# A change to a kernel

A Trainium2 kernel in raw Bass. Each change is traced through the code before it is run; then its result is given, and at the end why.

## The inputs

The reference program's inputs, by name, type and shape:

~~~text
L0_attn_x: float32 [4, 1024, 128]
L0_attn_wq: float32 [128, 128]
L0_attn_wk: float32 [128, 128]
L0_attn_wv: float32 [128, 128]
L0_attn_wo: float32 [128, 128]
L0_attn_bo: float32 [128]
L0_attn_cw1: float32 [16, 32, 1]
L0_attn_cb1: float32 [16, 32]
L0_attn_cw2: float32 [16, 32, 32]
L0_attn_cb2: float32 [16, 32]
L0_attn_cw3: float32 [16, 1, 32]
L0_attn_cb3: float32 [16, 1]
L0_ffn_router_w: float32 [8, 128]
L0_ffn_w1: float32 [8, 128, 512]
L0_ffn_b1: float32 [8, 512]
L0_ffn_w2: float32 [8, 512, 128]
L0_ffn_b2: float32 [8, 128]
L1_attn_Wqkv: float32 [384, 128]
L1_attn_Wout: float32 [128, 128]
L1_attn_alpha: float32 [16, 4]
L1_attn_beta: float32 [16, 4]
L1_ffn_Wqkv: float32 [6, 128, 3072]
L1_ffn_q_scale: float32 [6, 64]
L1_ffn_k_scale: float32 [6, 64]
L1_ffn_Wo: float32 [6, 1024, 128]
L1_ffn_ln_g: float32 [6, 128]
L1_ffn_ln_b: float32 [6, 128]
L1_ffn_W1: float32 [6, 128, 682]
L1_ffn_b1: float32 [6, 682]
L1_ffn_W2: float32 [6, 341, 128]
L1_ffn_b2: float32 [6, 128]
~~~

## The kernel

This version passes the check below. Parts that the changes do not touch are left out, as marked.

~~~python
from contextlib import ExitStack, contextmanager
import numpy as np
import concourse.bass as bass
from concourse import mybir
F32 = mybir.dt.float32
BF16 = mybir.dt.bfloat16
I32 = mybir.dt.int32
ALU = mybir.AluOpType
ACT = mybir.ActivationFunctionType
AX = mybir.AxisListType
P = 128
D = 128
BATCH = 4
SEQ = 1024
NT = BATCH * SEQ // P
TB = SEQ // P
@contextmanager
def stage_semaphores(nc, prefix):
    taken = []
    def sem(name):
        taken.append(nc.alloc_semaphore(name=f"{prefix}_{name}"))
        return taken[-1]
# ... lines 23 to 25 left out
def layernorm_rows(nc, name, src, dst, const, residual=False, first=None, last=None):
    with ExitStack() as ctx:
        sem = ctx.enter_context(stage_semaphores(nc, name))
# ... lines 29 to 76 left out
def local_attention_stage(nc, y_all, const, dram):
    H, DH, WIN = 16, 8, 7
    PAD = WIN // 2
    WH = WIN * H
    with ExitStack() as ctx:
        def sb(name, shape, dt=F32):
            return ctx.enter_context(nc.sbuf_tensor("a_" + name, shape, dt))
        sem = ctx.enter_context(stage_semaphores(nc, "a"))
        ident = const["ident"]
# ... lines 86 to 94 left out
        kt = sb("kt", [P, SEQ + 2 * PAD])
# ... lines 96 to 123 left out
        xin_ready, xt_turned, xt_ready, q_done, qkv_ready, prod_ready, prod_used, sc_done = (
            sem(s) for s in ("xin_ready", "xt_turned", "xt_ready", "q_done", "qkv_ready", "prod_ready", "prod_used", "sc_done"))
        sc_ready, sub_ready, exp_ready, fw_ready, fw_turned, fwt_ready, spread_done, out_done, stored = (
            sem(s) for s in ("sc_ready", "sub_ready", "exp_ready", "fw_ready", "fw_turned", "fwt_ready", "spread_done", "out_done", "stored"))
        conn_dram = nc.dram_tensor("a_conn_scratch", (WIN, H), F32, kind="Internal").ap()
        with nc.Block() as block:
# ... lines 130 to 147 left out
            def _(eng):
                eng.wait_ge(w_in, 16 * W_DMAS)
                with eng.Fori(0, BATCH) as b:
# ... lines 151 to 159 left out
                    for w in range(WIN):
                        eng.wait_ge(prod_ready, b * 2 * WIN + w + 1)
                        for t in range(TB):
                            mm = eng.matmul(pa[:, t // 4, (t % 4) * WH + w * H:(t % 4) * WH + (w + 1) * H],
                                            prod[w % 2][:, t * P:(t + 1) * P], head_sum[:, :], start=True, stop=True,
                                            skip_group_check=True)
# ... lines 166 to 172 left out
                    for w in range(WIN + 1):
# ... lines 174 to 180 left out
                        if w >= 1:
                            eng.wait_ge(prod_ready, b * 2 * WIN + WIN + w)
                            for t in range(TB):
                                mm = eng.matmul(pd[:, t // 4, (t % 4) * P:(t % 4 + 1) * P], prod[w % 2][:, t * P:(t + 1) * P],
                                                wo[:, :], start=(w == 1 and t % 4 == 0), stop=(w == WIN),
                                                skip_group_check=True)
                            mm.then_inc(prod_used, 1)
                    eng.sem_inc(out_done, 1)
            @block.scalar
            def _(eng):
# ... lines 191 to 196 left out
                with eng.Fori(0, BATCH) as b:
                    eng.wait_ge(xt_turned, b + 1)
                    eng.activation(xt[:, :], pa[:].rearrange("p a b -> p (a b)"), ACT.Copy).then_inc(xt_ready, 1)
                    for k, (dst, ps) in enumerate(((qt[:, :], pb), (kt[:, PAD:PAD + SEQ], pc), (vt[:, PAD:PAD + SEQ], pd))):
                        eng.wait_ge(q_done, 3 * b + k + 1)
                        eng.activation(dst, ps[:].rearrange("p a b -> p (a b)"), ACT.Copy,
                                       scale=(float(1.0 / np.float32(np.sqrt(DH))) if k == 0 else 1.0)).then_inc(qkv_ready, 1)
# ... lines 204 to 208 left out
                    eng.activation(sc[:], sc[:], ACT.Exp).then_inc(exp_ready, 1)
                    eng.wait_ge(fw_turned, b + 1)
                    eng.activation(fwt[:, :], pb[0:WH].rearrange("p a b -> p (a b)"), ACT.Copy).then_inc(fwt_ready, 1)
            @block.vector
            def _(eng):
# ... lines 214 to 225 left out
                eng.tensor_tensor(h2[:], h2[:], cb2[:, :].unsqueeze(1).broadcast_to((H, WIN, 32)), ALU.add).then_inc(h_ready, 1)
# ... lines 227 to 241 left out
                eng.tensor_scalar(conn[:, :], conn[:, :], crec[:, 0:1], None, ALU.mult).then_inc(conn_ready, 1)
# ... lines 243 to 247 left out
                with eng.Fori(0, BATCH) as b:
                    rows = y_all[:, bass.ds(b * TB, TB), :]
                    eng.tensor_copy(xin[:], rows).then_inc(xin_ready, 1)
                    for w in range(WIN):
# ... lines 252 to 255 left out
                        eng.tensor_tensor(prod[w % 2][:, :], qt[:, :], kt[:, w:w + SEQ], ALU.mult).then_inc(prod_ready, 1)
# ... lines 257 to 260 left out
                    eng.tensor_tensor(sc[:], sc[:], smax[:].unsqueeze(2).broadcast_to((P, TB, WIN, H)), ALU.subtract).then_inc(sub_ready, 1)
                    eng.wait_ge(exp_ready, b + 1)
# ... lines 263 to 272 left out
                    eng.tensor_tensor(fw[:], fw[:], rec[:].unsqueeze(2).broadcast_to((P, TB, WIN, H)), ALU.mult).then_inc(fw_ready, 1)
                    for w in range(WIN):
# ... lines 275 to 279 left out
                        eng.tensor_tensor(prod[(w + 1) % 2][:, :], (pa, pc)[w % 2][:].rearrange("p a b -> p (a b)"),
                                          vt[:, w:w + SEQ], ALU.mult).then_inc(prod_ready, 1)
# ... lines 282 to 285 left out
def experts_stage(nc, y_all, const, dram):
# ... lines 287 to 289 left out
    with ExitStack() as ctx:
        def sb(name, shape, dt=F32):
            return ctx.enter_context(nc.sbuf_tensor("b_" + name, shape, dt))
        sem = ctx.enter_context(stage_semaphores(nc, "b"))
        ident = const["ident"]
        router = sb("router", [P, E])
        ones = sb("ones", [P, P])
        before = sb("before", [P, P])
# ... lines 298 to 323 left out
        py = [ctx.enter_context(nc.psum_tensor(f"b_py{k}", [P, 4, D], F32)) for k in range(2)]
        pm = [ctx.enter_context(nc.psum_tensor(f"b_pm{k}", [P, 512], F32)) for k in range(2)]
        c_in, ones_ready, xin_ready, turned, xt_ready, routed, logit_ready = (
            sem(s) for s in ("c_in", "ones_ready", "xin_ready", "turned", "xt_ready", "routed", "logit_ready"))
        sub_ready, exp_ready, count_ready, total_ready, eq_ready, rank_ready, ranks_read = (
            sem(s) for s in ("sub_ready", "exp_ready", "count_ready", "total_ready", "eq_ready", "rank_ready", "ranks_read"))
        w_in = [sem("w_in0"), sem("w_in1")]
        expert_used, h_done, gelu_done, y_done, part_done = (
            sem(s) for s in ("expert_used", "h_done", "gelu_done", "y_done", "part_done"))
# ... lines 333 to 337 left out
        with nc.Block() as block:
            @block.sync
            def _(eng):
                eng.dma_start(router[:, :], dram["b_router"]).then_inc(c_in, 16)
                eng.dma_start(before[:, :], dram["b_before"]).then_inc(c_in, 16)
                def step(b, e, m, u, n):
# ... lines 344 to 348 left out
                    eng.dma_start(b2[u][:, :], dram["L0_ffn_b2"][one].broadcast_to((P, D))).then_inc(w_in[u], 16)
# ... lines 350 to 359 left out
            def _(eng):
                eng.wait_ge(c_in, 32)
                with eng.Fori(0, NT // 2) as pair:
                    for u in range(2):
                        n = pair * 2 + u
                        eng.wait_ge(xin_ready, n + 1)
                        eng.wait_ge(xt_ready, pair * 2)
                        eng.transpose(pm[u][:, 0:P], xin[u][:, :], ident[:, :]).then_inc(turned, 1)
                eng.wait_ge(xt_ready, NT)
                for n in range(NT):
                    mm = eng.matmul(ph[0][:, n * E:(n + 1) * E], xt[:, n * P:(n + 1) * P], router[:, :], start=True, stop=True,
                                    skip_group_check=True)
# ... lines 372 to 381 left out
                eng.matmul(ph[2][:, 0:NT * E], ones[:, :], flat, start=True, stop=True).then_inc(rank_ready, 1)
# ... lines 383 to 400 left out
            def _(eng):
                with eng.Fori(0, NT // 2) as pair:
                    for u in range(2):
                        n = pair * 2 + u
                        eng.wait_ge(turned, n + 1)
                        eng.activation(xt[:, bass.ds(n * P, P)], pm[u][:, 0:P], ACT.Copy).then_inc(xt_ready, 1)
                eng.wait_ge(routed, 1)
                eng.activation(score[:].rearrange("p b e t -> p b t e"), ph[0][:, 0:NT * E].rearrange("p (b t e) -> p b t e", b=BATCH, t=TB),
                               ACT.Copy).then_inc(logit_ready, 1)
                eng.wait_ge(sub_ready, 1)
                eng.activation(score[:], score[:], ACT.Exp).then_inc(exp_ready, 1)
# ... lines 412 to 420 left out
            def _(eng):
                with eng.Fori(0, NT // 2) as pair:
                    for u in range(2):
                        n = pair * 2 + u
                        eng.wait_ge(turned, pair * 2)
# ... lines 426 to 432 left out
                eng.wait_ge(exp_ready, 1)
# ... lines 434 to 444 left out
                with eng.Fori(0, 30) as k:
# ... lines 446 to 449 left out
                    eng.tensor_reduce(count[:, :], above[:], AX.X, ALU.add).then_inc(count_ready, 1)
# ... lines 451 to 460 left out
                eng.tensor_reduce(count[:, :], above[:], AX.X, ALU.add).then_inc(count_ready, 1)
# ... lines 462 to 482 left out
                def step(b, e, m, u, n):
                    eng.wait_ge(w_in[u], (n + 1) * (16 * W_DMAS))
                    for half in range(2):
                        tiles = slice(4 * half, 4 * half + 4)
                        eng.wait_ge(y_done, m * 2 + half + 1)
                        eng.tensor_tensor(part[:, tiles, :], py[half][:], b2[u][:, :].unsqueeze(1).broadcast_to((P, 4, D)), ALU.add).then_inc(part_done, 1)
# ... lines 489 to 495 left out
                    eng.sem_inc(expert_used, 1)
                pairs(eng, step)
def fourier_attention_stage(nc, y_all, const, dram):
    H, DH = 16, 8
# ... lines 500 to 504 left out
    with ExitStack() as ctx:
        def sb(name, shape, dt=F32):
            return ctx.enter_context(nc.sbuf_tensor("c_" + name, shape, dt))
        sem = ctx.enter_context(stage_semaphores(nc, "c"))
        ident = const["ident"]
# ... lines 510 to 533 left out
        on = sb("on", [P, TB, D])
# ... lines 535 to 551 left out
        c_in, zeroed, f_done, f_ready, parts_ready, out_dram_done, placed = (
            sem(s) for s in ("c_in", "zeroed", "f_done", "f_ready", "parts_ready", "out_dram_done", "placed"))
        xin_ready, turned, xt_ready, qkv_done, qkv_ready, hi_ready = (
            sem(s) for s in ("xin_ready", "turned", "xt_ready", "qkv_done", "qkv_ready", "hi_ready"))
        s1_ready, mx_done, negm_ready, m_turned, m_ready, m_out, m_in = (
            sem(s) for s in ("s1_ready", "mx_done", "negm_ready", "m_turned", "m_ready", "m_out", "m_in"))
        vg_ready, s2_ready, exp_done, pv_done, o_read, o_turned, on_ready = (
            sem(s) for s in ("vg_ready", "s2_ready", "exp_done", "pv_done", "o_read", "o_turned", "on_ready"))
        on_turned, ont_ready, out_done, batch_done = (
            sem(s) for s in ("on_turned", "ont_ready", "out_done", "batch_done"))
# ... lines 562 to 568 left out
        with nc.Block() as block:
            @block.sync
            def _(eng):
# ... lines 572 to 574 left out
                for r in range(PARTS):
                    eng.dma_start(qp[ROWS + 8 * r:ROWS + 8 * r + 8, :, :],
                                  dram["c_query_basis"][Q_PART[r]].unsqueeze(1).broadcast_to((8, H, SEQ))).then_inc(c_in, 16)
# ... lines 578 to 581 left out
                for r in range(PARTS):
                    eng.dma_start(kp[ROWS + 8 * r:ROWS + 8 * r + 8, :, :],
                                  k_dram[K_PART[r]].rearrange("(h d) t -> d h t", d=DH)).then_inc(placed, 16)
                eng.wait_ge(placed, 16 * PARTS)
                with eng.Fori(0, BATCH) as b:
# ... lines 587 to 591 left out
                    for r in range(PARTS):
                        eng.dma_start(qp[8 * r:8 * r + 8, :, :], q_dram[Q_PART[r]].rearrange("(h d) t -> d h t", d=DH)).then_inc(placed, 16)
                        eng.dma_start(kp[8 * r:8 * r + 8, :, :], k_dram[K_PART[r]].rearrange("(h d) t -> d h t", d=DH)).then_inc(placed, 16)
# ... lines 595 to 603 left out
            def _(eng):
                eng.memset(vg[:], 0.0)
                eng.memset(ve[:], 1.0)
                eng.drain().then_inc(zeroed, 1)
            @block.tensor
            def _(eng):
# ... lines 610 to 614 left out
                with eng.Fori(0, BATCH) as b:
# ... lines 616 to 630 left out
                    def body(g, G, maxima):
                        live = g is not None
                        for c in range(max(N1 if maxima else 0, N2 + LAG if live else 0)):
                            if maxima and c < N1:
# ... lines 635 to 641 left out
                                eng.matmul(ps[:, bank, 0:nk], qp[0:FEAT, bass.ds(head, 1), qt * P:(qt + 1) * P].rearrange("p a q -> p (a q)"),
                                           kp[0:FEAT, bass.ds(head, 1), k0:k0 + nk].rearrange("p a q -> p (a q)"),
                                           start=not diag, stop=True, skip_group_check=True).then_inc(s1_ready, 1)
# ... lines 645 to 671 left out
                        if live:
                            for blk in range(2):
# ... lines 674 to 678 left out
                                mm.then_inc(o_turned, 1)
                        if maxima:
# ... lines 681 to 683 left out
                            eng.transpose(ps[0:GROUP * TB, MB, 0:P], negm[:, :], ident[:, :]).then_inc(m_turned, 1)
# ... lines 685 to 698 left out
            def _(eng):
                eng.wait_ge(f_done, 1)
                eng.activation(kf[:, :], flat(ps[:, 0:2, :]), ACT.Copy).then_inc(f_ready, 1)
                eng.drain()
                eng.activation(kparts[:, 0, :], kf[:, :], ACT.Copy).then_inc(hi_ready, 1)
                eng.wait_ge(zeroed, 1)
                with eng.Fori(0, BATCH) as b:
                    eng.wait_ge(turned, b + 1)
                    eng.activation(xt[:, :], flat(ps[:, 0:2, :]), ACT.Copy).then_inc(xt_ready, 1)
                    for k, (dst, parts) in enumerate(((qf, qparts), (kf, kparts))):
# ... lines 709 to 712 left out
                        eng.activation(dst[:, :], flat(ps[:, 2 + 2 * k:4 + 2 * k, :]), ACT.Copy,
                                       scale=(float(DH) ** -0.5 if k == 0 else 1.0)).then_inc(qkv_ready, 1)
                        eng.drain()
                        eng.activation(parts[:, 0, :], dst[:, :], ACT.Copy).then_inc(hi_ready, 1)
# ... lines 717 to 721 left out
                    def body(g, G, maxima):
                        if g is not None:
                            eng.wait_ge(pv_done, G * N2)
                            eng.activation(vg[:, :, :, 0:DH + 1].rearrange("p t h d -> p t h d"),
                                           ve[:, :, bass.ds(g * GROUP, GROUP), :], ACT.Copy).then_inc(vg_ready, 1)
# ... lines 727 to 734 left out
                    eng.activation(ont[:, :], flat(ps[:, 0:2, :]), ACT.Copy).then_inc(ont_ready, 1)
            @block.vector
            def _(eng):
# ... lines 738 to 745 left out
                eng.sem_inc(parts_ready, 1)
                with eng.Fori(0, BATCH) as b:
# ... lines 748 to 751 left out
                    eng.sem_inc(parts_ready, 1)
                    def body(g, G, maxima):
                        live = g is not None
                        for c in range(max(N1 if maxima else 0, N2 + LAG if live else 0)):
                            if maxima and c < N1:
                                hh, (qt, k0, nk, diag) = c // len(S1), S1[c % len(S1)]
                                eng.wait_ge(s1_ready, (G + 1) * N1 + c + 1)
                                eng.tensor_reduce(mx[:, hh, qt, k0 // 512:k0 // 512 + 1], ps[:, S1B[c % 2], 0:nk], AX.X, ALU.max).then_inc(mx_done, 1)
# ... lines 760 to 763 left out
                        if live:
                            for blk in range(2):
                                eng.wait_ge(o_turned, 2 * G + blk + 1)
# ... lines 767 to 772 left out
                        if maxima:
# ... lines 774 to 777 left out
                            eng.tensor_scalar(negm[:, :].rearrange("p (h t) -> p h t", t=TB), mx[:, :, :, 0], -1.0, None, ALU.mult).then_inc(negm_ready, 1)
# ... lines 779 to 791 left out
def local_transformer_stage(nc, xw, const, dram):
    LAYERS, HEADS, DH, WIN = 6, 16, 64, 32
    INNER = HEADS * DH
# ... lines 795 to 797 left out
    with ExitStack() as ctx:
        def sb(name, shape, dt=F32):
            return ctx.enter_context(nc.sbuf_tensor("d_" + name, shape, dt))
        sem = ctx.enter_context(stage_semaphores(nc, "d"))
        ident, neg_half = const["ident"], const["neg_half"]
# ... lines 803 to 809 left out
        qk_scale_rows = sb("qk_scale_rows", [P, 2, 2, DH])
        rot_base = sb("rot_base", [P, 2, 2, TB, DH])
        rot = sb("rot", [P, 2, 2, TB, DH])
# ... lines 813 to 819 left out
        qk_raw = sb("qk_raw", [P, 2, HEADS, DH])
        qk_sq = sb("qk_sq", [P, 2, HEADS, DH])
        qk_part = [sb(f"qk_part{p}", [P, 2, HEADS, DH]) for p in range(2)]
        qk_swap = sb("qk_swap", [P, 2, HEADS, DH])
        sq_sum = sb("sq_sum", [P, 2 * HEADS])
# ... lines 825 to 842 stand in the diff
        last_a = sb("last_a", [P, 1])
        last_f = sb("last_f", [P, 1])
        stats = sb("stats", [P, 6])
        mv = sb("mv", [P, 2])
        var_eps = sb("var_eps", [P, 1])
# ... lines 848 to 852 left out
        lin = sb("lin", [P, FF])
        hid = sb("hid", [P, FF])
        hid_t = sb("hid_t", [P, 3, P])
        ysum = sb("ysum", [P, D])
# ... lines 857 to 862 stand in the diff
        begun, xn0, lnv0, lnr0 = sem("begun"), sem("xn0"), sem("lnv0"), sem("lnr0")
        xin_ready, tx_ready, xs_ready = sem("xin_ready"), sem("tx_ready"), sem("xs_ready")
        qk_ready, v_ready, t_ready, sq_ready = sem("qk_ready"), sem("v_ready"), sem("t_ready"), sem("sq_ready")
# ... lines 866 to 873 stand in the diff
        hid_ready, f5_ready, hidt_ready, w2_ready, y_done = (
            sem("hid_ready"), sem("f5_ready"), sem("hidt_ready"), sem("w2_ready"), sem("y_done"))
        layer_end = {e: sem("end_" + e) for e in ("pe", "act", "dve", "pool", "sp")}
        def end_layer(eng, who, ended):
            eng.drain()
            eng.sem_inc(layer_end[who], 1)
            eng.wait_ge(tab_in, 64)
# ... lines 881 to 896 stand in the diff
        with nc.Block() as block:
            @block.sync
            def _(eng):
                for dst, src in ((rot_base, "rot_base"), (mask, "d_mask"), (ident_b, "ident_b"), (keep, "d_keep")):
                    eng.dma_start(dst[:], dram[src]).then_inc(tab_in, 16)
                def load_qkv(layer):
                    eng.dma_start(wqkv[:, :], dram["L1_ffn_Wqkv"][bass.ds(layer - 1, 1)].rearrange("l d n -> (l d) n")).then_inc(wqkv_in, 16)
                def load_others(layer):
                    one = bass.ds(layer - 1, 1)
                    eng.dma_start(qk_scale_rows[:].rearrange("p a b d -> p (a b d)"),
                                  dram["d_qk_scale"][one].broadcast_to((P, 4 * DH))).then_inc(scale_in, 16)
                    eng.dma_start(wo[:, :, :], dram["L1_ffn_Wo"][one].rearrange("l (c p) n -> p (l c) n", p=P)).then_inc(w_in, 16)
                    eng.dma_start(w1[:, :], dram["L1_ffn_W1"][one].rearrange("l d n -> (l d) n")).then_inc(w_in, 16)
                    eng.dma_start(w2[:, 0:2, :], dram["L1_ffn_W2"][one, 0:256].rearrange("l (c p) n -> p (l c) n", p=P)).then_inc(w_in, 16)
                    eng.dma_start(w2[0:FF - 256, 2, :], dram["L1_ffn_W2"][one, 256:FF].rearrange("l p n -> (l p) n")).then_inc(w_in, 16)
                    eng.dma_start(b1_rows[:, :], dram["L1_ffn_b1"][one].broadcast_to((P, 2 * FF))).then_inc(w_in, 16)
# ... lines 913 to 925 stand in the diff
                def slot(l, i, n, p, live):
                    a, s, f, g = live(0), live(1), live(2), live(3)
                    def qk(c):
                        if c == 0:
                            eng.wait_ge(xs_ready, n + 1)
                            if s:
                                eng.wait_ge(qk_evac, 4 * n)
                            if f:
                                eng.wait_ge(v_evac, 2 * (n - 1))
                        elif c == 1 and f:
                            eng.wait_ge(t_evac, 4 * (n - 1))
                        elif c == 3:
                            eng.wait_ge(qk_evac, 4 * n + 1)
                        eng.matmul(ring[c % 3][:, :], xs_a[p][:, :], wqkv[:, c * 512:(c + 1) * 512],
                                   start=True, stop=True).then_inc(qk_ready, 1)
                    def turn(c):
                        if c == 0:
# ... lines 943 to 945 left out
                            elif f:
                                eng.wait_ge(t_evac, 4 * (n - 1))
                                eng.wait_ge(v_evac, 2 * (n - 1))
# ... lines 949 to 962 left out
                    def score_pair(j):
                        if j == 0:
# ... lines 965 to 968 left out
                            for odd in range(2):
                                eng.matmul(sp[:, odd, :, :], ident_b[:, :],
                                           mask[:, bass.ds((i + TB - 1) % TB, 1), :].broadcast_to((P, 8, 2 * WIN)),
                                           start=True, stop=False, skip_group_check=True)
                        for odd in range(2):
                            r = 64 * odd
                            for w in range(4):
                                mm = eng.matmul(sp[32 * w:32 * w + 32, odd, j, :], qt[r:r + 64, j, 32 * w:32 * w + 32],
                                                kt[1 - p][r:r + 64, j, 32 * w:32 * w + 64],
                                                start=False, stop=True, skip_group_check=True, tile_position=(r, 32 * w))
# ... lines 979 to 982 left out
                    if first(i):
                        eng.wait_ge(wqkv_in, 16 * (l + 1))
                        eng.wait_ge(tab_in, 64)
                        eng.wait_ge(xin_ready, n + 1)
                        eng.transpose(small[:, TX, :], xin[0][:, :], ident[:, :]).then_inc(tx_ready, 1)
# ... lines 988 to 1001 stand in the diff
                        eng.wait_ge(x1_ready, n - 2)
                        eng.transpose(small[:, F13, :], x1[:, :], ident[:, :]).then_inc(f1_ready, 1)
                    if a:
                        qk(3)
# ... lines 1006 to 1009 left out
                    if g:
                        eng.wait_ge(xsf_ready, n - 2)
                        eng.transpose(small[:, F2Y, :], xs_f[:, :], ident[:, :]).then_inc(f2_ready, 1)
# ... lines 1013 to 1015 left out
                    if g:
                        eng.wait_ge(xnf_ready, n - 2)
                        eng.transpose(small[:, F13, :], xnf[:, :], ident[:, :]).then_inc(f3_ready, 1)
                    if s:
                        values(1)
                    if a and live(-1):
# ... lines 1022 to 1024 left out
                        eng.transpose(small[:, TX, :], xin[1 - p][:, :], ident[:, :]).then_inc(tx_ready, 1)
# ... lines 1026 to 1038 left out
                    if g:
                        eng.wait_ge(hid_ready, n - 2)
                        for c, (lo, w) in enumerate(FFC):
                            mm = eng.transpose(op[0:w, c, :], hid[:, lo:lo + w], ident[:, :])
# ... lines 1043 to 1046 left out
                    if g:
                        eng.wait_ge(hidt_ready, n - 2)
                        if a and live(-1):
                            eng.wait_ge(xs_ready, n + 2)
                        for c, (lo, w) in enumerate(FFC):
# ... lines 1052 to 1068 stand in the diff
            def _(eng):
# ... lines 1070 to 1083 stand in the diff
                        eng.wait_ge(t_ready, 4 * (n - 1) + c + 1)
                        half = c // 2
                        src = ring[(c + 1) % 3][:, :].rearrange("p (j t) -> p j t", t=P)
# ... lines 1087 to 1092 stand in the diff
                            eng.wait_ge(ss_ready, n)
                        for c in range(4):
                            eng.wait_ge(qk_ready, 4 * n + c + 1)
                            eng.activation(qk_raw[:, c // 2, 8 * (c % 2):8 * (c % 2) + 8, :].rearrange("p h d -> p (h d)"),
# ... lines 1097 to 1102 stand in the diff
                        eng.drain()
                        eng.activation(kt[p][:, :, 0:WIN], kt[1 - p][:, :, P:P + WIN], ACT.Copy,
                                       scale=keep[:, bass.ds((i + TB - 1) % TB, 1)]).then_inc(kcarry, 1)
                    if s:
                        for c in range(2):
# ... lines 1108 to 1127 stand in the diff
                        w = FFC[2][1]
                        eng.activation(hid_t[0:w, 2, :], op[0:w, 2, :], ACT.Copy)
                        eng.drain().then_inc(hidt_ready, 1)
# ... lines 1131 to 1145 stand in the diff
                    eng.tensor_copy(dst[64:128, 0:1], last[64:128, :])
                    eng.drain()
                    eng.tensor_scalar(last[64:128, :], src[64:128, P - 1:P], keep[64:128, bass.ds(i % TB, 1)], None, ALU.mult)
                    eng.drain().then_inc(done, 1)
                def slot(l, i, n, p, live):
                    a, s, f, g = live(0), live(1), live(2), live(3)
# ... lines 1152 to 1154 left out
                    if first(i):
                        eng.wait_ge(scale_in, 16 * (l + 1))
                        eng.wait_ge(tab_in, 64)
                        eng.wait_ge(zeroed, 1)
                        for which in range(2):
                            for cs in range(2):
                                eng.tensor_tensor(rot[:, which, cs, :, :], rot_base[:, which, cs, :, :],
                                                  qk_scale_rows[:, which, cs:cs + 1, :].broadcast_to((P, TB, DH)), ALU.mult)
                        eng.drain().then_inc(tables, 1)
# ... lines 1164 to 1179 stand in the diff
                            eng.wait_ge(t_ready, 4 * (n - 1))
                        eng.tensor_tensor(part[:, 0], qk_raw[:, 0],
                                          rot[:, 0, 0, bass.ds(i % TB, 1), :].broadcast_to((P, HEADS, DH)), ALU.mult)
# ... lines 1183 to 1195 stand in the diff
                        eng.drain()
                        eng.bn_aggr(mv[:, :], stats[:, :])
                        eng.drain()
                        eng.tensor_scalar(var_eps[:, :], mv[:, 1:2], 1e-5, None, ALU.add).then_inc(var_ready, 1)
                        eng.wait_ge(rstd_ready, n - 2)
                        eng.tensor_scalar(xnf[:, :], small[:, F2Y, :], mv[:, 0:1], rstd[:, 0:1], ALU.subtract, ALU.mult).then_inc(xnf_ready, 1)
                    if g:
                        eng.wait_ge(f3_ready, n - 2)
                        eng.tensor_scalar(xnf_t[:, :], small[:, F13, :], ln_gb[:, 0:1], ln_gb[:, 1:2], ALU.mult, ALU.add).then_inc(xnft_ready, 1)
                    if a:
                        eng.wait_ge(qk_evac, 4 * n + 4)
                        eng.tensor_tensor(part[:, 1], qk_raw[:, 1],
                                          rot[:, 1, 0, bass.ds(i % TB, 1), :].broadcast_to((P, HEADS, DH)), ALU.mult)
                    if g:
                        eng.wait_ge(w1_ready, n - 2)
                        eng.tensor_tensor(gate_in[:, :], op[:, 4:8, :].rearrange("p c t -> p (c t)")[:, 0:FF], b1_rows[:, FF:], ALU.add)
                        eng.tensor_tensor(lin[:, :], op[:, 0:4, :].rearrange("p c t -> p (c t)")[:, 0:FF], b1_rows[:, 0:FF], ALU.add)
                        eng.drain().then_inc(gate_ready, 1)
                    if a and live(-1):
# ... lines 1215 to 1218 left out
                    if g:
                        eng.wait_ge(gelu_ready, n - 2)
                        eng.tensor_tensor(hid[:, :], lin[:, :], gate[:, :], ALU.mult).then_inc(hid_ready, 1)
# ... lines 1222 to 1226 left out
                    if g:
                        eng.wait_ge(w2_ready, n - 2)
                        eng.tensor_tensor(ysum[:, :], small[:, F2Y, :], b2_rows[:, :], ALU.add)
                        eng.drain()
                        eng.tensor_tensor(xw[:, bass.ds(i - 3, 1), :].rearrange("p a d -> p (a d)"), ysum[:, :], x1[:, :], ALU.add).then_inc(y_done, 1)
                    if s:
                        eng.wait_ge(s_ready, n)
                        eng.tensor_reduce(smax[:], sp[:].rearrange("p o j k -> p (o j) k"), AX.X, ALU.max)
                        eng.drain()
                        eng.tensor_tensor(probs[:], sp[:].rearrange("p o j k -> p (o j) k"), smax[:, :].unsqueeze(2).broadcast_to((P, HEADS, 2 * WIN)),
                                          ALU.subtract).then_inc(sub_ready, 1)
                    if a:
                        eng.wait_ge(swap_ready, n + 1)
                        flat = part[:].rearrange("p a h d -> p (a h d)")
                        eng.tensor_tensor(flat, flat, qk_swap[:].rearrange("p a h d -> p (a h d)"), ALU.add)
                        eng.drain()
                    if a:
                        eng.wait_ge(rn_ready, n + 1)
                        heads = part[:].rearrange("p a h d -> p (a h) d")
                        eng.tensor_tensor(heads, heads, rnorm[:, :].unsqueeze(2).broadcast_to((P, 2 * HEADS, DH)),
                                          ALU.mult).then_inc(rope_ready, 1)
# ... lines 1248 to 1254 stand in the diff
                def slot(l, i, n, p, live):
                    a, s, f, g = live(0), live(1), live(2), live(3)
                    def squares(which):
                        raw = qk_raw[:, which].rearrange("p h d -> p (h d)")
                        return eng.tensor_tensor(qk_sq[:, which].rearrange("p h d -> p (h d)"), raw, raw, ALU.mult)
# ... lines 1260 to 1271 stand in the diff
                            eng.wait_ge(ss_ready, n)
                        squares(0)
                    if g:
                        eng.wait_ge(var_ready, n - 2)
                        eng.tensor_tensor(rstd[:, :], var_eps[:, :], neg_half[:, 0:1], ALU.pow).then_inc(rstd_ready, 1)
                    if a and live(-1):
                        eng.wait_ge(tx_ready, n + 1)
                        row = xw[:, bass.ds(i + 1, 1), :].rearrange("p a d -> p (a d)")
                        eng.tensor_tensor(xin[1 - p][:, :], row, ones[:, :], ALU.mult).then_inc(xin_ready, 1)
                    if a:
                        eng.wait_ge(qk_evac, 4 * n + 4)
                        squares(1).then_inc(sq_ready, 1)
                        if s:
                            eng.wait_ge(rope_ready, n)
                        hd = DH // 2
                        for which in range(2):
                            for out, src in ((0, hd), (hd, 0)):
                                eng.tensor_tensor(qk_swap[:, which, :, out:out + hd], qk_raw[:, which, :, src:src + hd],
                                                  rot[:, which, 1, bass.ds(i % TB, 1), out:out + hd].broadcast_to((P, HEADS, hd)),
                                                  ALU.mult)
                        eng.drain().then_inc(swap_ready, 1)
                    if a:
                        eng.wait_ge(ss_ready, n + 1)
                        eng.tensor_tensor(rnorm[:, :], sq_clip[:, :], neg_half[:, 0:2 * HEADS], ALU.pow).then_inc(rn_ready, 1)
                slots(eng, "pool", slot)
STAGES = (local_attention_stage, experts_stage, fourier_attention_stage, local_transformer_stage,)
def build(nc, dram, out):
    with ExitStack() as ctx:
        def sb(name, shape, dt=F32):
            return ctx.enter_context(nc.sbuf_tensor(name, shape, dt))
        x_all = sb("x_all", [P, NT, D])
        y_all = sb("y_all", [P, NT, D])
        const = {"ident": sb("ident", [P, P]), "neg_half": sb("neg_half", [P, 64])}
        made = ctx.enter_context(nc.semaphore("made"))
        with nc.Block() as block:
            @block.sync
            def _(eng):
                eng.dma_start(const["ident"][:, :], dram["ident"]).then_inc(made, 16)
# ... lines 1310 to 1403 left out
~~~

## The check

Each version is built for the chip and then run in the instruction-level simulator with its race detector on. The run must end, and the outputs must be finite and agree with the reference within bounds. A version can fail by a data race, a semaphore race, a deadlock, NaN or inf, wrong values, a read of memory that it has not written, or a refusal by the build. The simulator fills memory that was never written with NaN and refuses most reads of bytes that still belong to an earlier tile. The race detector takes semaphore waits and drains, with what follows from them, as order. Queue order serves between TensorE's matmuls and transposes, except in the row-tile case below; on another engine it does not order a compute instruction's write after an earlier compute instruction's read, whatever the distance. It also counts as data races, when nothing orders them, two engines on one PSUM bank and 32-partition quadrant, reads included; two matmuls from different row tiles of one tiling mode into one bank and quadrant; and two Pool instructions in which different Q7 cores both read or both write the same 16 partitions, the cores being counted from each operand's start partition. A wait on an engine's compute instruction covers its earlier compute instructions. Most reads of SBUF or PSUM bytes last written under another tensor's name are refused, padding included.

## Change 1, to the kernel above

~~~diff
--- before.py
+++ after.py
@@ -825,18 +825,16 @@
         sq_clip = sb("sq_clip", [P, 2 * HEADS])
         rnorm = sb("rnorm", [P, 2 * HEADS])
         v_sb = [sb(f"v{p}", [P, INNER]) for p in range(2)]
-        v_prev = sb("v_prev", [P, INNER])
+        v_up = [sb(f"v_up{p}", [P, INNER]) for p in range(2)]
         qt = sb("qt", [P, 8, P])
         kt = [sb(f"kt{p}", [P, 8, WIN + P]) for p in range(2)]
         smax = sb("smax", [P, HEADS])
         probs = sb("probs", [P, HEADS, 2 * WIN])
         psum_row = sb("psum_row", [P, HEADS])
         prec = sb("prec", [P, HEADS])
-        probs_n = sb("probs_n", [P, HEADS, 2 * WIN])
         own_t = sb("own_t", [P, HEADS, WIN])
         prev_t = sb("prev_t", [P, HEADS, WIN])
-        band = sb("band", [P, HEADS, P])
-        band_prev = sb("band_prev", [P, HEADS, WIN])
+        o_rows = sb("o_rows", [P, HEADS, DH])
         ot = sb("ot", [P, 8, P])
         x1 = sb("x1", [P, D])
         xs_f = sb("xs_f", [P, P])
@@ -857,6 +855,7 @@
         ring = [ctx.enter_context(nc.psum_tensor(f"d_ring{k}", [P, 512], F32)) for k in range(3)]
         sp = ctx.enter_context(nc.psum_tensor("d_sp", [P, 2, 8, 2 * WIN], F32))
         op = ctx.enter_context(nc.psum_tensor("d_op", [P, 8, P], F32))
+        op_heads = op[:].rearrange("p c (u d) -> p (c u) d", d=DH)
         small = ctx.enter_context(nc.psum_tensor("d_small", [P, 4, P], F32))
         TX, F13, F2Y, WO = range(4)
         wqkv_in, scale_in, w_in, tab_in, tables, zeroed = sem("wqkv_in"), sem("scale_in"), sem("w_in"), sem("tab_in"), sem("tables"), sem("zeroed")
@@ -866,8 +865,8 @@
         qk_evac, v_evac, t_evac, blocks_ready = sem("qk_evac"), sem("v_evac"), sem("t_evac"), sem("blocks_ready")
         ss_ready, rn_ready, swap_ready, rope_ready = sem("ss_ready"), sem("rn_ready"), sem("swap_ready"), sem("rope_ready")
         kcarry, s_ready, sub_ready, exp_ready = sem("kcarry"), sem("s_ready"), sem("sub_ready"), sem("exp_ready")
-        rec_ready, pn_ready, band_ready = sem("rec_ready"), sem("pn_ready"), sem("band_ready")
-        pv_ready, ot_ready, wo_ready, vprev_ready = sem("pv_ready"), sem("ot_ready"), sem("wo_ready"), sem("vprev_ready")
+        v_up_ready, o_rows_ready, o_turned, pv_begun = sem("v_up_ready"), sem("o_rows_ready"), sem("o_turned"), sem("pv_begun")
+        pv_ready, ot_ready, wo_ready = sem("pv_ready"), sem("ot_ready"), sem("wo_ready")
         x1_ready, f1_ready, xsf_ready, f2_ready = sem("x1_ready"), sem("f1_ready"), sem("xsf_ready"), sem("f2_ready")
         var_ready, rstd_ready, xnf_ready, f3_ready = sem("var_ready"), sem("rstd_ready"), sem("xnf_ready"), sem("f3_ready")
         xnft_ready, w1_ready, gate_ready, gelu_ready = sem("xnft_ready"), sem("w1_ready"), sem("gate_ready"), sem("gelu_ready")
@@ -881,16 +880,18 @@
             for other, s in layer_end.items():
                 if other != who:
                     eng.wait_ge(s, ended)
+        def layer_slots(eng, who, slot, l):
+            for i in range(4):
+                slot(l, i, l * NT + i, i % 2, lambda lag, i=i: 0 <= i - lag < NT)
+            with eng.Fori(2, NT // 2 - 1) as pair:
+                for u in range(2):
+                    i = pair * 2 + u
+                    slot(l, i, l * NT + i, u, lambda lag: True)
+            for i in range(NT - 2, NT + 3):
+                slot(l, i, l * NT + i, i % 2, lambda lag, i=i: 0 <= i - lag < NT)
         def slots(eng, who, slot):
             with eng.Fori(0, LAYERS) as l:
-                for i in range(4):
-                    slot(l, i, l * NT + i, i % 2, lambda lag, i=i: 0 <= i - lag < NT)
-                with eng.Fori(2, NT // 2 - 1) as pair:
-                    for u in range(2):
-                        i = pair * 2 + u
-                        slot(l, i, l * NT + i, u, lambda lag: True)
-                for i in range(NT - 2, NT + 3):
-                    slot(l, i, l * NT + i, i % 2, lambda lag, i=i: 0 <= i - lag < NT)
+                layer_slots(eng, who, slot, l)
                 end_layer(eng, who, l + 1)
         def first(i):
             return isinstance(i, int) and i == 0
@@ -913,13 +914,22 @@
                     eng.dma_start(b2_rows[:, :], dram["L1_ffn_b2"][one].broadcast_to((P, D))).then_inc(w_in, 16)
                     eng.dma_start(ln_gb[:, :], dram["d_ln_gb"][one].rearrange("l p c -> (l p) c")).then_inc(w_in, 16)
                 load_qkv(1)
+                eng.wait_ge(zeroed, 1)
+                def slot(l, i, n, p, live):
+                    if first(i):
+                        load_others(l + 1)
+                    if live(1):
+                        eng.wait_ge(v_evac, 2 * n)
+                        eng.dma_start(v_up[1 - p][WIN:P, :], v_sb[1 - p][0:P - WIN, :]).then_inc(v_up_ready, 16)
+                        eng.dma_start(v_up[1 - p][0:WIN, :], v_sb[p][P - WIN:P, :]).then_inc(v_up_ready, 16)
                 with eng.Fori(1, LAYERS) as layer:
-                    load_others(layer)
+                    layer_slots(eng, "sp", slot, layer - 1)
                     eng.wait_ge(v_ready, 2 * NT * layer)
                     load_qkv(layer + 1)
                     end_layer(eng, "sp", layer)
-                load_others(LAYERS)
+                layer_slots(eng, "sp", slot, LAYERS - 1)
                 end_layer(eng, "sp", LAYERS)
+                eng.wait_ge(v_up_ready, 32 * LAYERS * NT)
             W_DMAS = 7
             @block.tensor
             def _(eng):
@@ -988,14 +998,19 @@
                     if a:
                         qk(0)
                     if g:
+                        eng.wait_ge(o_rows_ready, n - 2)
+                        for c in range(INNER // P):
+                            mm = eng.transpose(op[:, c, :], o_rows[:, 2 * c:2 * c + 2, :].rearrange("p h d -> p (h d)"), ident[:, :])
+                        mm.then_inc(o_turned, 1)
+                    if a:
+                        qk(1)
+                    if g:
                         eng.wait_ge(ot_ready, n - 2)
                         if live(4):
                             eng.wait_ge(y_done, n - 3)
                         for c in range(INNER // P):
                             mm = eng.matmul(small[:, WO, :], ot[:, c, :], wo[:, c, :], start=(c == 0), stop=(c == 7))
                         mm.then_inc(wo_ready, 1)
-                    if a:
-                        qk(1)
                     if a:
                         qk(2)
                     if g:
@@ -1052,17 +1067,17 @@
                             mm = eng.matmul(small[:, F2Y, :], hid_t[0:w, c, :], w2[0:w, c, :], start=(c == 0), stop=(c == 2))
                         mm.then_inc(w2_ready, 1)
                     if f:
-                        eng.wait_ge(band_ready, n - 1)
-                        if g:
-                            eng.wait_ge(vprev_ready, n - 2)
+                        eng.wait_ge(blocks_ready, n - 1)
+                        eng.wait_ge(v_up_ready, 32 * (n - 1))
+                        eng.sem_inc(pv_begun, 1)
                         for h in range(HEADS):
-                            r = 64 * (h % 2)
                             at = 8 * (h % 2) + h // 2
-                            eng.matmul(op[r:r + 64, h // 2, :], v_sb[p][:, h * DH:(h + 1) * DH], band[:, at, :],
-                                       start=True, stop=False, skip_group_check=True, tile_position=(0, r))
-                            mm = eng.matmul(op[r:r + 64, h // 2, 0:WIN], v_prev[96:128, h * DH:(h + 1) * DH],
-                                            band_prev[96:128, at, :],
-                                            start=False, stop=True, skip_group_check=True, tile_position=(96, r))
+                            for k, (blocks, v) in enumerate(((own_t, v_sb[p]), (prev_t, v_up[p]))):
+                                for w in range(4):
+                                    r = slice(32 * w, 32 * w + 32)
+                                    mm = eng.matmul(op_heads[r, h, :], blocks[r, at, :], v[r, h * DH:(h + 1) * DH],
+                                                    start=(k == 0 and h % 8 == 0), stop=(k == 1), skip_group_check=True,
+                                                    tile_position=(32 * w, 32 * w))
                         mm.then_inc(pv_ready, 1)
                 slots(eng, "pe", slot)
             @block.scalar
@@ -1070,14 +1085,6 @@
                 eng.wait_ge(tab_in, 64)
                 def slot(l, i, n, p, live):
                     a, s, f, g = live(0), live(1), live(2), live(3)
-                    def band_windows(lo, hi):
-                        for w in range(lo, hi):
-                            r = slice(32 * w, 32 * w + 32)
-                            eng.activation(band[r, :, r], own_t[r, :, :], ACT.Copy)
-                            if w:
-                                eng.activation(band[32 * w - 32:32 * w, :, r], prev_t[r, :, :], ACT.Copy)
-                            else:
-                                eng.activation(band_prev[96:128, :, :], prev_t[0:32, :, :], ACT.Copy)
                     def evac_turned(c):
                         if c == 0 and f:
                             eng.wait_ge(s_ready, n - 1)
@@ -1087,6 +1094,11 @@
                         dst = (qt[:, 4 * half:4 * half + 4, :] if c % 2 == 0
                                else kt[1 - p][:, 4 * half:4 * half + 4, WIN:])
                         eng.activation(dst, src, ACT.Copy).then_inc(t_evac, 1)
+                    def evac_attended():
+                        eng.wait_ge(o_turned, n - 2)
+                        eng.activation(ot[:], op[:], ACT.Copy).then_inc(ot_ready, 1)
+                    if g and not a:
+                        evac_attended()
                     if a:
                         if s:
                             eng.wait_ge(swap_ready, n)
@@ -1097,6 +1109,8 @@
                                            ring[c % 3][:, :], ACT.Copy).then_inc(qk_evac, 1)
                             if c == 0 and g:
                                 eng.activation(table_probe[:, 0:1], neg_half[:, 0:1], ACT.Gelu)
+                            if c == 1 and g:
+                                evac_attended()
                     if s:
                         for c in range(4):
                             evac_turned(c)
@@ -1108,20 +1122,13 @@
                             eng.wait_ge(v_ready, 2 * (n - 1) + c + 1)
                             if c == 0 and g:
                                 eng.wait_ge(pv_ready, n - 2)
-                                eng.wait_ge(vprev_ready, n - 2)
+                            if c == 0 and f:
+                                eng.wait_ge(v_up_ready, 32 * (n - 1))
                             eng.activation(v_sb[1 - p][:, c * 512:(c + 1) * 512], ring[(2 + c) % 3][:, :],
                                            ACT.Copy).then_inc(v_evac, 1)
-                    if f:
-                        eng.wait_ge(blocks_ready, n - 1)
-                        if g:
-                            eng.wait_ge(pv_ready, n - 2)
-                        band_windows(0, 3)
                     if g:
                         eng.wait_ge(gate_ready, n - 2)
                         eng.activation(gate[:], gate_in[:], ACT.Gelu).then_inc(gelu_ready, 1)
-                    if f:
-                        band_windows(3, 4)
-                        eng.drain().then_inc(band_ready, 1)
                     if g:
                         eng.wait_ge(f5_ready, n - 2)
                         eng.activation(hid_t[:, 0:2, :], op[:, 0:2, :], ACT.Copy)
@@ -1131,15 +1138,10 @@
                     if s:
                         eng.wait_ge(sub_ready, n)
                         eng.activation(probs[:], probs[:], ACT.Exp, scale=8.0).then_inc(exp_ready, 1)
-                    if f:
-                        eng.wait_ge(pv_ready, n - 1)
-                        if g:
-                            eng.wait_ge(wo_ready, n - 2)
-                        eng.activation(ot[:], op[:], ACT.Copy).then_inc(ot_ready, 1)
-                        eng.activation(v_prev[96:128, :], v_sb[p][96:128, :], ACT.Copy).then_inc(vprev_ready, 1)
                 slots(eng, "act", slot)
             @block.vector
             def _(eng):
+                prec_by_head = prec[:, :].rearrange("p (u c) -> p c u", u=2).unsqueeze(3)
                 def shifted(dst, last, src, i, done):
                     eng.tensor_copy(dst[0:64, :], src[0:64, :])
                     eng.tensor_copy(dst[64:128, 1:P], src[64:128, 0:P - 1])
@@ -1164,16 +1166,22 @@
                         eng.wait_ge(tx_ready, n + 1)
                         shifted(xs_a[0], last_a, small[:, TX, :], i, xs_ready)
                     if g:
+                        eng.wait_ge(pv_ready, n - 2)
+                        eng.tensor_tensor(o_rows[:].rearrange("p (c u) d -> p c u d", u=2), op[:].rearrange("p c (u d) -> p c u d", d=DH),
+                                          prec_by_head.broadcast_to((P, HEADS // 2, 2, DH)), ALU.mult).then_inc(o_rows_ready, 1)
+                    if f:
+                        eng.wait_ge(exp_ready, n - 1)
+                        eng.tensor_reduce(psum_row[:], probs[:], AX.X, ALU.add)
+                        if g:
+                            eng.wait_ge(pv_ready, n - 2)
+                        eng.transpose(own_t[:], probs[:, :, WIN:2 * WIN])
+                        eng.transpose(prev_t[:], probs[:, :, 0:WIN])
+                        eng.drain().then_inc(blocks_ready, 1)
+                        eng.reciprocal(prec[:], psum_row[:])
+                    if g:
                         eng.wait_ge(wo_ready, n - 2)
                         eng.tensor_tensor(x1[:, :], xw[:, bass.ds(i - 3, 1), :].rearrange("p a d -> p (a d)"), small[:, WO, :],
                                           ALU.add).then_inc(x1_ready, 1)
-                    if f:
-                        eng.wait_ge(exp_ready, n - 1)
-                        eng.tensor_reduce(psum_row[:], probs[:], AX.X, ALU.add)
-                        eng.drain()
-                        if g:
-                            eng.wait_ge(pn_ready, n - 2)
-                        eng.reciprocal(prec[:], psum_row[:]).then_inc(rec_ready, 1)
                     if a:
                         eng.wait_ge(qk_evac, 4 * n + 2)
                         if f:
@@ -1183,13 +1191,6 @@
                     if g:
                         eng.wait_ge(f1_ready, n - 2)
                         shifted(xs_f, last_f, small[:, F13, :], i + TB - 3, xsf_ready)
-                    if f:
-                        eng.wait_ge(pn_ready, n - 1)
-                        if g:
-                            eng.wait_ge(band_ready, n - 2)
-                        eng.transpose(own_t[:], probs_n[:, :, WIN:2 * WIN])
-                        eng.transpose(prev_t[:], probs_n[:, :, 0:WIN])
-                        eng.drain().then_inc(blocks_ready, 1)
                     if g:
                         eng.wait_ge(f2_ready, n - 2)
                         eng.bn_stats(stats[:, :], small[:, F2Y, :])
@@ -1248,7 +1249,7 @@
                 slots(eng, "dve", slot)
             @block.gpsimd
             def _(eng):
-                for z in (band[:], band_prev[:], v_prev[:, :], kt[0][:], kt[1][:], last_a[:, :], last_f[:, :]):
+                for z in (v_sb[1][:, :], kt[0][:], kt[1][:], last_a[:, :], last_f[:, :]):
                     eng.memset(z, 0.0)
                 eng.memset(ones[:, :], 1.0)
                 eng.drain().then_inc(zeroed, 1)
@@ -1260,12 +1261,6 @@
                     if first(i):
                         eng.tensor_copy(xin[0][:, :], xw[:, 0, :]).then_inc(xin_ready, 1)
                         eng.wait_ge(tables, l + 1)
-                    if f:
-                        eng.wait_ge(rec_ready, n - 1)
-                        if g:
-                            eng.wait_ge(blocks_ready, n - 2)
-                        eng.tensor_tensor(probs_n[:], probs[:], prec[:, :].unsqueeze(2).broadcast_to((P, HEADS, 2 * WIN)),
-                                          ALU.mult).then_inc(pn_ready, 1)
                     if a:
                         eng.wait_ge(qk_evac, 4 * n + 2)
                         if s:
~~~

### Trace

1. Hunks in order.
 - Buffers: `v_prev`, `probs_n`, `band`, `band_prev` go; `v_up[0..1]` and `o_rows` come.
 - `op_heads` views `op` (two PSUM banks) as 16 heads of 64 columns.
 - Semaphores: four leave (`rec_ready`, `pn_ready`, `band_ready`, `vprev_ready`), four come (`v_up_ready`, `o_rows_ready`, `o_turned`, `pv_begun`).
 - `layer_slots` is split from `slots`.
 - Sync runs slots and shifts `v_sb` into `v_up` by DMA.
 - PE transposes `o_rows` into `op`, moves `qk(1)` before WO, and rebuilds PV with 32x32 tiles.
 - ACT drops `band_windows`, adds `evac_attended`, drops the old `ot` copy and adds a `v_up_ready` wait.
 - DVE adds the `o_rows` product and moves the sum, transposes and reciprocal.
 - Pool zeroes `v_sb[1]` and drops the `probs_n` product.

2. Space per partition. Removed: 4096 + 4096 + 8192 + 2048 = 18432 bytes. Added: 2 x 4096 + 4096 = 12288. SBUF use falls, PSUM is unchanged, and the semaphore count is equal.

3. PV algebra. `own_t[r, at, :]` is [32 keys, 32 queries] and `v[r, ...]` is [32, 64], so `op_heads[r, h, :]` receives rows of queries. Scores use `kt[1 - p][..., 32 * w:32 * w + 64]` with WIN carried columns in front, so the first 32 keys are the window before. `v_up[WIN:P] <- v_sb[0:P - WIN]` and `v_up[0:WIN] <- other v_sb[P - WIN:P]` give that window. The head index `at = 8 * (h % 2) + h // 2` matches `sp`'s (odd, j). `"p (u c) -> p c u"` maps prec index 8u+c to head 2c+u, as does `o_rows`' `(c u)`. Normalising after PV is linear, so it is equivalent.

4. PV flags. Does `start` only at `h % 8 == 0` lose sums? Heads 0..7 take 8 x 64 x 4 = 2048 bytes, exactly one bank. For k=0, h=0, each w clears its own quadrant of bank 0; heads 1..7 then find clear bits, overwrite at k=0 and add at k=1. h=8 does the same in bank 1. The Trainium skill's PSUM page gives this as an allowed idiom with disjoint columns. Each row tile 32w writes only quadrant w, so no two row tiles meet in one bank and quadrant. Closed.

5. `v_up` timing. At slot n sync waits `v_evac, 2 * n` (tile n-1 evacuated). At i=1, layer 0: n=1, wait 2, copy `v_sb[0][0:96]` and `v_sb[1][96:128]`. The latter is Pool's memset, ordered by `wait_ge(zeroed, 1)`; later layers read finite old data, which the mask must suppress as it did for `v_prev`. At i=2, tile 1 overwrites `v_sb[1]` after `v_up_ready, 32 * (n - 1)` = 32, so both reads have ended. At a middle n=10, tile 9 overwrites tile 7 after count 288, which is all DMAs through tile 8, and `pv_ready` 8, which is PV through tile 7.

6. Can `v_up_ready` be met by a later DMA's partial increments? The Trainium skill's DMA page warns of exactly this for DMAs sharing a semaphore. Slot n+1's DMAs need `v_evac` 2(n+1), and ACT produces those only after waiting for 32n. So one tile's pair is in flight at a time; a wait on 32n needs both complete. At i=1 of a new layer ACT does not wait, but PE at i=33 waited 32 x 32(l+1) before its `end_layer` increment, which all engines await. Closed.

7. Overwriting `v_up[1 - p]` at slot n replaces tile n-3's copy. `v_evac` 2n follows ACT's wait on `pv_ready, n - 2`, which covers PV of tile n-3. At i=1,2 the layer barrier covers it. PE reads `v_sb[p]` after `v_up_ready, 32 * (n - 1)`, whose DMAs were issued after `v_evac` 2(n-1). Both operands are therefore ordered despite the loss of `band_ready`.

8. `op` ownership around slot n. PV tile n-3 ends slot n-1; DVE waits `pv_ready, n - 2` and reads; PE waits `o_rows_ready, n - 2` and transposes; ACT waits `o_turned, n - 2` and copies to `ot`; PE waits `ot_ready, n - 2` before WO and anything later into `op`. Between `o_turned` and `ot_ready` PE issues only `qk(1)` into `ring[1]`. PV follows PE's wait on `hidt_ready`, which covers ACT's read of `op`; DVE's gate and linear reads precede `hid_ready`. At i=2 there is no g, but the previous layer's barrier stands. No bank conflict.

9. Is there a cycle in the new order? ACT evacuates c=0 and c=1, then awaits `o_turned`. PE issues `qk(0)`, transposes, `qk(1)`, then awaits `ot_ready`. c=1's `qk_ready` therefore comes before PE blocks. In the lines printed, DVE's work before `x1` awaits only `pv_ready` n-2 and `exp_ready` n-1, both from slot n-1. For i=32..34, `if g and not a` runs the evacuation first, and PE's transposes need only DVE. Sync at slot n waits on ACT of slot n; ACT there waits for DMAs of slot n-1. No cycle.

10. DVE hazards. The `prec` read in `o_rows` and the later `reciprocal` write have the transposes' `eng.drain()` between them. The reciprocal's own read of `psum_row` follows that drain too. Its result is read next slot: slot 2 has drains in the s and a parts, slot 33 has `shifted`'s drains. `own_t` is overwritten after `pv_ready, n - 2`. DVE's `probs` overwrite follows the drain, and its earlier read follows `exp_ready, n - 1`.

11. `o_rows` reuse: PE's earlier transposes precede the PV that signals `pv_ready`. `ot` reuse: the previous WO precedes this slot's `o_turned`. Both are covered by a wait on a later PE instruction.

12. Does moving WO expose the `small` bank? PE has waited `xs_ready, n + 1` in `qk(0)`, or no a runs, and `y_done, n - 3` before WO. DVE's x1 read is followed by PE's `x1_ready` wait before F13. Closed.

13. Removed Pool and ACT waits. Pool's `rnorm` and `qk_swap` writes remain behind `rope_ready, n`; `rstd` behind `var_ready`. ACT's `hid_t` write is behind `f5_ready`, later in PE's queue than the prior W2. Its exp is behind `sub_ready`.

14. Legality. The `o_rows` product has one PSUM and one SBUF input, with at most three free dims on `prec`, in the form of `smax[:].unsqueeze(2).broadcast_to(...)`. DMAs move SBUF rows by dim 0. `pv_begun` is never awaited, so no wait on it can race. Sync's `l = layer - 1` yields `load_others(layer)` as before, and the `end_layer` counts 1..6 match.

15. Weighing: no fault was found. The riskiest access is the DMA pair reading `v_sb` and filling `v_up` on a shared semaphore, closed by ACT's `eng.wait_ge(v_up_ready, 32 * (n - 1))` ahead of `v_evac`. Omitted lines leave some doubt, but a pass is forecast.

Verdict before the run: it passes the check (chance of passing: 86 in 100).

### Result

The version passed the check. It also gave the right result on a Trainium2 chip.

## Why change 1 passed

A near version failed with a data race:

~~~text
RaceCondition: Single-core race (core 0)
WRITE(d_v1) without proper synchronization with prior op READ(d_v1) that updates d_v_up_ready to 32, but this WRITE only waited on d_v_up_ready >= 0 since its last clear or decrement (4 increments before that are not counted). The prior op is SDMA packets on HWDGE queue of SP (qSPDynamicHW) engines 0,1,2,3,4,5,6,7,8,9,10,11,12,13,14,15 (#271 on engine 0).
Prior Instruction I-5242 :  SP DMACopy out=[dt.float32@d_v_up0_set:[[1024, 32], [1, 1024]]] in=[dt.float32@d_v1_set+98304:[[1024, 32], [1, 1024]]] queue=qSPDynamicHW mode=Copy oob_is_err=True cce_op=AluOpType.bypass single_packet=False ant_dge_precooked=False  update:S[d_v_up_ready]+=16
[cut]
~~~

From that version to this one:

~~~diff
--- before.py
+++ after.py
@@ -1123,4 +1123,5 @@
                             if c == 0 and g:
                                 eng.wait_ge(pv_ready, n - 2)
+                            if c == 0 and f:
                                 eng.wait_ge(v_up_ready, 32 * (n - 1))
                             eng.activation(v_sb[1 - p][:, c * 512:(c + 1) * 512], ring[(2 + c) % 3][:, :],
~~~

The weakest place is slot `i=2`, where `f` holds but `g` does not. There ACT evacuates tile 1 into `v_sb[1 - p]`, which is `v_sb[1]`. At slot 1 sync had issued `v_up[1 - p][0:WIN, :], v_sb[p][P - WIN:P, :]` with p=1, a DMA that reads rows 96 to 127 of that same buffer.

In the near version the wait on `v_up_ready` stood under `if c == 0 and g:`, so slot 2 skipped it. The message names this read: I-5242 takes `d_v1_set+98304`, and 96 x 1024 = 98304. It writes `d_v_up0` and brings `d_v_up_ready` to 32, while the write of `d_v1` had waited only for 0. The writer is cut from the message; it is likely ACT's evacuation of tile 1.

Here `if c == 0 and f:` guards `eng.wait_ge(v_up_ready, 32 * (n - 1))`, so at n=2 ACT waits for 32, both DMAs of slot 1. Slot 1 of a layer needs no such wait: tile 0 goes to `v_sb[0]`, and earlier reads ended before the layer barrier.

The rule is in the Trainium skill's DMA page, and the message shows a case of it: of the values of a DMA's semaphore, only the full completion count shows that all its data has landed.

The trace in hindsight. The forecast was right, and by the real cause. Step 5 decided it: it tests `i=2` and closes the overwrite of `v_sb[1]` with the count 32, the wait that the near version lacked there. Step 6 adds that the shared count cannot be met early, since slot n+1's DMAs need evacuations made after ACT's wait for 32n. Recounted: 18432 bytes out and 12288 in; 288 = 32 x 9 at n=10; 32 slots of 32 increments per layer. Step 9's account of what DVE awaits before `x1` rests partly on left-out lines; the pass settles that no deadlock or race was met in the run.

To carry over. To carry over, as a check: when a DMA starts reading a double-buffered tile that another engine rewrites, look at the first pipeline slot in which a buffer is rewritten and no barrier orders the two: a wait on the DMA's full count that is to order them must be guarded by a stage that is live there, not by one that becomes live a slot later.
